# A change to a kernel

A Trainium2 kernel in raw Bass. Each change is traced through the code before it is run; then its result is given, and at the end why.

## The inputs

From the reference program:

~~~python
kernel_name = 'mk_early_fusion_d2_tok_img1024_r4_dbd7f9'
~~~

The reference program's inputs, by name, type and shape:

~~~text
x: float32 [16, 96, 96, 3]
txt: float32 [16, 77, 256]
L0_tok_W_proj: float32 [256, 768]
L0_tok_b_proj: float32 [256]
L0_tok_pos_emb: float32 [36, 256]
L0_attn_qkv_w: float32 [256, 768]
L0_attn_qkv_b: float32 [768]
L0_attn_out_w: float32 [256, 256]
L0_attn_out_b: float32 [256]
L0_ffn_up: float32 [8, 512, 256]
L0_ffn_gate: float32 [8, 512, 256]
L0_ffn_down: float32 [8, 256, 512]
L0_ffn_router: float32 [8, 256]
L0_ffn_w_up_s: float32 [512, 256]
L0_ffn_w_gate_s: float32 [512, 256]
L0_ffn_w_down_s: float32 [256, 512]
L1_attn_in_proj_w: float32 [512, 256]
L1_attn_in_proj_b: float32 [512]
L1_attn_conv_w: float32 [256, 1, 4]
L1_attn_conv_b: float32 [256]
L1_attn_x_proj_w: float32 [96, 256]
L1_attn_x_proj_b: float32 [96]
L1_attn_dt_proj_w: float32 [256, 64]
L1_attn_dt_proj_b: float32 [256]
L1_attn_A_log: float32 [1, 16]
L1_attn_D_param: float32 [256]
L1_attn_out_proj_w: float32 [256, 256]
L1_attn_out_proj_b: float32 [256]
L1_attn_skip_proj_w: float32 [256, 256]
L1_attn_skip_proj_b: float32 [256]
L1_ffn_clip_x: float32 [1]
L1_ffn_clip_down: float32 [1]
L1_ffn_w_gate: float32 [704, 256]
L1_ffn_w_up: float32 [704, 256]
L1_ffn_w_down: float32 [256, 704]
~~~

## The kernel

This version passes the check below. Parts that the changes do not touch are left out, as marked.

~~~python
from contextlib import ExitStack
import numpy as np
import concourse.bass as bass
from concourse import mybir
F32 = mybir.dt.float32
BF16 = mybir.dt.bfloat16
I32 = mybir.dt.int32
ALU = mybir.AluOpType
ACT = mybir.ActivationFunctionType
AX = mybir.AxisListType
P = 128
B, IMG, TXT, D = 16, 36, 77, 256
S = IMG + TXT
SROWS = S // 16 * 16
ATTN_LOADS = 9
T = B * S
KT = D // P
PATCH = 768
PK = PATCH // P
HEADS, HD = 16, 16
QUADS = HEADS // 4
HT8 = P // HD
EXPERTS, HID = 8, 512
HT = HID // P
EPS = 1e-5
LN_OPS, LN_VAR = 11, 7
CHOICE_OPS = 6
WORK = 9472
NEG = -1e30
UP, GATE, DOWN, EW = 0, KT * HID, 2 * KT * HID, 2 * KT * HID + HT * D
STATES, TAPS, RANK = 16, 4, 64
GB = 2
GROUPS = B // GB
N = GB * S
CHUNKS = STATES // 2
FFN, FT, FP = 704, 6, 128
FLAST = FFN - (FT - 1) * FP
# ... lines 38 to 43 stand in the diff
OPENING = 1
AT_SKIP = (3, 4)
FIRST_SEQS, OTHER_SEQS = slice(0, GB), slice(GB, B)
BUT_ONE_SEQS, ONE_SEQ = slice(0, B - 1), slice(B - 1, B)
ROUTER_BANKS = (0, 1, 3, 4)
TAIL_SEQS = 4
FIRST_TURNS = (2, 7)
EARLY_SEQS, LAST_SEQS = slice(0, B - GB), slice(B - GB, B)
FG = 4
ETILE = 128
ETILES = (T + EXPERTS * (ETILE - 1)) // ETILE
SLOTS = ETILES * ETILE
C_ID, C_MQ, C_UP = 0, 128, 128 + S
C_REP = C_UP + S
C_E8 = C_REP + 32
C_K128 = C_E8 + EXPERTS
NK128 = (T + ETILE - 1) // ETILE
C_TILE = C_K128 + NK128
C_RES = C_TILE + ETILES
C_RES8 = C_RES + EXPERTS * B
C_TOKEN = C_RES8 + EXPERTS
C_NOBODY = C_TOKEN + B
NCONST = C_NOBODY + 1
class Seq:
    def __init__(self, eng, sem, base=0):
        self.eng, self.sem, self.base, self.n = eng, sem, base, 0
    def done(self, instruction):
        instruction.then_inc(self.sem, 1)
        self.n += 1
    def wait(self):
        self.eng.wait_ge(self.sem, self.base + self.n)
    def step(self, instruction):
        self.done(instruction)
        self.wait()
def build(nc, a, out):
    ctx = ExitStack()
    with ctx:
        def sb(name, shape, dt=F32):
            return ctx.enter_context(nc.sbuf_tensor(name, shape, dt))
        def sem(name):
            return ctx.enter_context(nc.semaphore(name))
# ... lines 85 to 105 left out
        def view(store, at, shape, parts=P):
# ... lines 107 to 115 left out
            def take(self, shape, parts=P):
                v = view(self.store, self.at, shape, parts)
                self.at += int(np.prod(shape))
                assert self.at <= self.store.shape[1], self.at
                return v
        pl = Place(arena)
# ... lines 122 to 126 left out
        pl = Place(work)
# ... lines 128 to 154 left out
        pl = Place(work)
# ... lines 156 to 178 left out
        xg_named = [pl.take((D + 1,)) for _ in range(2)]
        xg = [t[:, 0:D] for t in xg_named]
        xgT = [pl.take((KT, ETILE)) for _ in range(2)]
        e_gate = [pl.take((HID,)) for _ in range(2)]
        e_h = [pl.take((HID,)) for _ in range(2)]
        e_hT = pl.take((HT, ETILE))
        e_y = [pl.take((D,)) for _ in range(2)]
        w_int = [pl.take((D // 2,), FP).bitcast(BF16) for _ in range(2)]
        slot_token = sb("slot_token", [P, ETILES], I32)
        apart = sb("apart", [P, ETILES])
        slots_in = nc.dram_tensor("slots_in", (SLOTS, D + 1), F32).ap()
        answers_e = nc.dram_tensor("answers_e", (T + SLOTS, D), F32).ap()
        pl = Place(sh_w)
        in_w = pl.take((KT, 2 * D))
        in_b = pl.take((2 * KT,))
        conv_w = pl.take((KT, TAPS))
        conv_b = pl.take((KT,))
        rank_w = pl.take((KT, RANK))
        rank_b = pl.take((1,), RANK)
        bc_w = pl.take((KT, 96))
        bc_b = pl.take((1,), 96)
        dt_w = pl.take((D,), RANK)
        dt_b = pl.take((KT,))
        a_neg = pl.take((STATES,))
        d_par = pl.take((KT,))
        out_w = pl.take((KT, D))
        skip_w = pl.take((KT, D))
        outskip_b = pl.take((D,), 2)
        c_rows = [nc.dram_tensor(f"c_rows{n}", (STATES, N), F32).ap() for n in range(2)]
        pl = Place(xT2_flat)
        conv_diag = pl.take((KT, TAPS, P))
        d_diag = pl.take((KT, P))
        pick = pl.take((32 * P // 2,), 96).bitcast(BF16).rearrange("p (j m) -> p j m", j=32)
        pl = Place(arena)
        xn3 = [pl.take((D,), S) for _ in range(GB)]
        x3T = [pl.take((KT, N)) for _ in range(2)]
        xpad = pl.take((KT, GB, TAPS - 1 + S))
        silu_res = [pl.take((KT, N)) for _ in range(2)]
        xc = [pl.take((KT, N)) for _ in range(2)]
        rankT = pl.take((N,), RANK)
# ... lines 219 to 225 stand in the diff
        delta = [pl.take((KT, N)) for _ in range(2)]
        dx = [pl.take((KT, N)) for _ in range(2)]
        drive = [pl.take((2, KT, N)) for _ in range(2)]
        state = [pl.take((2, KT, N)) for _ in range(2)]
        c_all = [pl.take((STATES, N)) for _ in range(2)]
        read = [pl.take((2, KT, N)) for _ in range(2)]
        yT = pl.take((KT, N))
        guq = sb("guq", [P, KT, 2 * FT * FP], BF16)
        gq, uq = guq[:, :, 0:FT * FP], guq[:, :, FT * FP:2 * FT * FP]
        dq = sb("dq", [FP, FT, D], BF16)
        wscale = sb("wscale", [P, 3, FT])
        winv = sb("winv", [P, 2 * FT])
        clips = sb("clips", [P, 2])
        clip_sig = sb("clip_sig", [P, 2])
        raw_gu = xn2_all[0:FP, :, 0:D]
        pl = Place(arena)
        hid = pl.take((FT, T), FP)
        f_gate = [pl.take((FG * S,), FP) for _ in range(4)]
        f_up = [pl.take((FG * S,), FP) for _ in range(2)]
        fmax = pl.take((FT * FG,), FP)
        amax = pl.take((1,))
        amax1 = pl.take((4,), 1)
        xscale = pl.take((2,))
        hscale = pl.take((2,))
        gscale = pl.take((FT,), FP)
        uscale = pl.take((FT,), FP)
        dscale = pl.take((D,))
        dcol = pl.take((KT,))
        diag_d = pl.take((KT, P))
        answer_f = [pl.take((D,), S) for _ in range(2)]
        xqf = [pl.take((4, D), S) for _ in range(2)]
        xqb = [pl.take((4 * D // 2,), S).bitcast(BF16).rearrange("p (b d) -> p b d", b=4) for _ in range(2)]
        xqT = pl.take((KT * T // 2,)).bitcast(BF16).rearrange("p (k t) -> p k t", k=KT)
        pl4 = Place(work)
        hq = pl4.take((FT * T // 2,), FP).bitcast(BF16).rearrange("p (m t) -> p m t", m=FT)
        const_in, tok_in, txt_in, attn_in = sem("const_in"), sem("tok_in"), sem("txt_in"), sem("attn_in")
        cast_done, pool_set = sem("cast_done"), sem("pool_set")
        tok_ps, tokT_ready, tokback_ps, img_ready = sem("tok_ps"), sem("tokT_ready"), sem("tokback_ps"), sem("img_ready")
        stats_done, dve_ln, act_ln = sem("stats_done"), sem("dve_ln"), sem("act_ln")
        xn_ready, xnT_ps, xT_ready = sem("xn_ready"), sem("xnT_ps"), sem("xT_ready")
        qk_ps, qk_ready, v_ps, v_ready = sem("qk_ps"), sem("qk_ready"), sem("v_ps"), sem("v_ready")
        score_ps, negmax_ready = sem("score_ps"), sem("negmax_ready")
        probsT_ps, probs_ready, av_ps = sem("probsT_ps"), sem("probs_ready"), sem("av_ps")
        attn_copied, attnT_ps, rsum_ready, attn_ready = sem("attn_copied"), sem("attnT_ps"), sem("rsum_ready"), sem("attn_ready")
        attn_nT_ps, attn_nT_ready = sem("attn_nT_ps"), sem("attn_nT_ready")
        oproj_ps, resid1_ready, bias_added = sem("oproj_ps"), sem("resid1_ready"), sem("bias_added")
        kz_ready, turned_dve, turned_act = sem("kz_ready"), sem("turned_dve"), sem("turned_act")
        out_done, token_kept = sem("out_done"), sem("token_kept")
        moe_in, experts_in, slots_zeroed = sem("moe_in"), sem("experts_in"), sem("slots_zeroed")
        xn2_ready, xn2T_ps, xT2_ready = sem("xn2_ready"), sem("xn2T_ps"), sem("xT2_ready")
        logits_ps, route, chosen_ready, counts_ps, slots_ready = (sem("logits_ps"), sem("route"), sem("chosen_ready"),
                                                                 sem("counts_ps"), sem("slots_ready"))
        sgate_ps, sup_ps, sgate_ready, sh_ready = sem("sgate_ps"), sem("sup_ps"), sem("sgate_ready"), sem("sh_ready")
        sdown_ps, sresid_ready = sem("sdown_ps"), sem("sresid_ready")
        scattered, xg_in, xgT_ps, xgT_ready = sem("scattered"), [sem("xg_in0"), sem("xg_in1")], sem("xgT_ps"), sem("xgT_ready")
        egate_ps, eup_ps, egate_ready, eh_ready = sem("egate_ps"), sem("eup_ps"), sem("egate_ready"), sem("eh_ready")
        ehT_ps, ehT_ready, ey_ps, ey_ready, ey_out = (sem("ehT_ps"), sem("ehT_ready"), sem("ey_ps"), sem("ey_ready"),
                                                     [sem("ey_out0"), sem("ey_out1")])
        ssm_in, aneg_done, diag_done, pick_done, pads_zero = (sem("ssm_in"), sem("aneg_done"), sem("diag_done"), sem("pick_done"),
                                                             sem("pads_zero"))
# ... lines 286 to 292 stand in the diff
        yT_ready, ssm_ps, resid3_ready = sem("yT_ready"), sem("ssm_ps"), sem("resid3_ready")
        pair_ready, decay_zero, shift_ready = sem("pair_ready"), sem("decay_zero"), sem("shift_ready")
        patch_in = [sem(f"patch_in{n}") for n in range(PK // 2)]
        clip_in, ffn_d_in = sem("clip_in"), sem("ffn_d_in")
        ffn_in, wq_step, wq_ready, wqT_ps, wqT_ready = sem("ffn_in"), sem("wq_step"), sem("wq_ready"), sem("wqT_ps"), sem("wqT_ready")
        f_step, xn4_ready, amax_ready, amaxT_ps, scale_ready, scale_ps = (sem("f_step"), sem("xn4_ready"), sem("amax_ready"),
                                                                      sem("amaxT_ps"), sem("scale_ready"), sem("scale_ps"))
        dscale_ready, dscaleT_ps, clip_exp = sem("dscale_ready"), sem("dscaleT_ps"), sem("clip_exp")
        xq_ready, xqT_ps, xqT_ready = sem("xq_ready"), sem("xqT_ps"), sem("xqT_ready")
        fgate_ps, fup_ps, fgate_ready = sem("fgate_ps"), sem("fup_ps"), sem("fgate_ready")
        hid_even, hid_odd, fup_ready = sem("hid_even"), sem("hid_odd"), sem("fup_ready")
        hmax_ready, hq_even, hq_odd, fdown_ps, fy_ready, final_ready = (sem("hmax_ready"), sem("hq_even"), sem("hq_odd"),
                                                                     sem("fdown_ps"), sem("fy_ready"), sem("final_ready"))
        fscale_ready = sem("fscale_ready")
        xmax_ready, xround, xclip, hround, hclip = sem("xmax_ready"), sem("xround"), sem("xclip"), sem("hround"), sem("hclip")
        gathered, resid2_ready = [sem(f"gathered{n}") for n in range(B // 4)], sem("resid2_ready")
        block = ctx.enter_context(nc.Block())
        @block.sync
        def _(sp):
            for part in range(PK // 2):
                k = slice(2 * part, 2 * part + 2)
                sp.dma_start(tok_w[:, k, :], a["tok_w"][:, k, :]).then_inc(patch_in[part], 16)
                sp.dma_start(patches[:, k, :], a["patches"][:, k, :]).then_inc(patch_in[part], 16)
            sp.dma_start(tok_bias, a["tok_b"]).then_inc(tok_in, 16)
            sp.dma_start(pos, a["pos"]).then_inc(tok_in, 16)
            sp.dma_start(const[:, :], a["const"]).then_inc(const_in, 16)
            sp.dma_start(resid[IMG:S, :, :], a["txt"].rearrange("b s d -> s b d")).then_inc(txt_in, 16)
            for dst, name in ((qk_w, "qk_w"), (qk_b, "qk_b"), (v_w, "v_w"), (o_w, "o_w"), (head_mask, "head_mask")):
                sp.dma_start(dst, a[name]).then_inc(attn_in, 16)
            for dst, name in ((v_b, "v_b"), (o_b, "o_b")):
                sp.dma_start(dst[0:SROWS], a[name].broadcast_to([SROWS, D])).then_inc(attn_in, 16)
                sp.dma_start(dst[SROWS:S], a[name]).then_inc(attn_in, 16)
            for c, name in enumerate(("clip_x", "clip_h")):
                sp.dma_start(clips[:, c:c + 1], a[name].broadcast_to([P, 1])).then_inc(clip_in, 16)
            for dst, name in ((router_w[:, :, :], "router_w"), (sh_w[:, :], "sh_w")):
                sp.dma_start(dst, a[name]).then_inc(moe_in, 16)
            sp.wait_ge(pool_set, 1)
            sp.wait_ge(cast_done, 4 + KT + 2)
            sp.dma_start(slots_in.rearrange("(t p) d -> p t d", p=P),
                         zero.unsqueeze(1).broadcast_to([P, ETILES, D + 1])).then_inc(slots_zeroed, 16)
            sp.wait_ge(tokback_ps, B // 2)
# ... lines 334 to 358 left out
                sp.wait_ge(ey_out[par], 16 * (ETILES // 2))
            for n in range(B // 4):
                theirs = answers_e[4 * n * S:4 * (n + 1) * S].rearrange("(b s) d -> s b d", s=S)
                for rows in (slice(0, SROWS), slice(SROWS, S)):
                    sp.dma_start(xn2[rows, 4 * n:4 * n + 4, :], theirs[rows]).then_inc(gathered[n], 16)
            for g in range(GROUPS):
                par = g % 2
                sp.wait_ge(proj_ready, 4 * g + 2)
                sp.dma_start(c_rows[par], bc[STATES:2 * STATES, :]).then_inc(c_out, 16)
                sp.wait_ge(c_out, 16 * (g + 1))
                if g >= 2:
                    sp.wait_ge(read_ready, CHUNKS * (g - 1) + 2)
                sp.dma_start(c_all[par], c_rows[par].unsqueeze(0).broadcast_to([P, STATES, N])).then_inc(c_in[par], 16)
            for n in range(B // 2):
                sp.wait_ge(final_ready, 2 * n + 2)
                for rows in (slice(0, SROWS), slice(SROWS, S)):
                    sp.dma_start(out[2 * n:2 * n + 2, rows].rearrange("b s d -> s b d"), resid[rows, 2 * n:2 * n + 2, :]).then_inc(out_done, 16)
            sp.wait_ge(out_done, 16 * B)
        def pool_attention(pool):
            def spread_keys(b):
                pool.wait_ge(qk_ready, b + 1)
                pool.tensor_tensor(kz, qkT[:, KT:2 * KT, :].unsqueeze(2).broadcast_to([P, KT, 2, S]),
                                   head_mask.unsqueeze(1).unsqueeze(3).broadcast_to([P, KT, 2, S]), ALU.mult).then_inc(kz_ready, 1)
            def add_bias(b):
                pool.wait_ge(xn_ready, b + 1)
                pool.wait_ge(kz_ready, b + 1)
                pool.tensor_tensor(resid[:, b, :], resid[:, b, :], o_b, ALU.add).then_inc(bias_added, 1)
                pool.wait_ge(bias_added, b + 1)
            pool.wait_ge(attn_in, ATTN_LOADS * 16)
            pool.wait_ge(pool_set, 7)
            with pool.Fori(0, B) as b:
                spread_keys(b)
                add_bias(b)
        def pool_ffn(pool):
            pool.sem_inc(hid_odd, 2)
            for i in range(1, FG * FT, 2):
                g, m = i // FT, i % FT
                pool.wait_ge(fgate_ready, i + 1)
                pool.wait_ge(fup_ready, i // 2 + 3)
                pool.tensor_tensor(hid[:, m, g * 4 * S:(g + 1) * 4 * S], f_up[i // 2 % 2], f_gate[i % 4], ALU.mult).then_inc(hid_odd, 1)
            for b in range(B):
# ... lines 400 to 421 stand in the diff
                    pool.wait_ge(read_used, k + 1)
                    pool.tensor_tensor(read[kp], state[kp], c_all[par][:, 2 * c:2 * c + 2, :].unsqueeze(2).broadcast_to([P, 2, KT, N]), ALU.mult)\
                        .then_inc(read_ready, 1)
                    if c < CHUNKS - 1:
# ... lines 426 to 433 stand in the diff
                    step(2 * i + 1 + half, 1 - half, 16 * i + 16 + 16 * half)
            step(GROUPS - 1, 1, 16 * (GROUPS // 2), more=False)
        @block.gpsimd
        def _(pool):
            pool.memset(zero[:, 0:D], 0.0).then_inc(pool_set, 1)
            pool.memset(onesf[:, :], 1.0).then_inc(pool_set, 1)
            pool.memset(round_at[:, 0:1], ROUND).then_inc(pool_set, 1)
            pool.memset(round_at[:, 1:2], -ROUND).then_inc(pool_set, 1)
            pool.memset(ones2[:, :], 1.0).then_inc(pool_set, 1)
            for half in vh:
                pool.memset(half, 1.0).then_inc(pool_set, 1)
            pool_attention(pool)
            pool.wait_ge(slots_zeroed, 16)
            pool.wait_ge(slots_ready, 1)
            pool.wait_ge(xn2_ready, B)
            for b in range(B):
                pool.indirect_dma_start(slots_in, bass.IndirectOffsetOnAxis(ap=slot[:, b:b + 1], axis=0), xn2_named[:, b, :], None).then_inc(scattered, 16)
            def keep_tokens(j):
                pool.wait_ge(xg_in[j % 2], 16 * (j // 2) + 16)
                named = xg_named[j % 2][:, D:D + 1]
                pool.tensor_scalar(apart[:, j:j + 1], named, float(T), float(P * j), ALU.is_ge, ALU.mult).then_inc(token_kept, 1)
                pool.wait_ge(token_kept, 3 * j + 1)
                pool.tensor_tensor(apart[:, j:j + 1], named, apart[:, j:j + 1], ALU.add).then_inc(token_kept, 1)
                pool.wait_ge(token_kept, 3 * j + 2)
                pool.tensor_copy(slot_token[:, j:j + 1], apart[:, j:j + 1]).then_inc(token_kept, 1)
            keep_tokens(0)
            keep_tokens(1)
            for j in range(ETILES):
                pool.wait_ge(ey_ready, j + 2)
                pool.wait_ge(token_kept, 3 * j + 3)
                pool.indirect_dma_start(answers_e, bass.IndirectOffsetOnAxis(ap=slot_token[:, j:j + 1], axis=0), e_y[j % 2], None)\
                    .then_inc(ey_out[j % 2], 16)
                if j + 2 < ETILES:
                    keep_tokens(j + 2)
            pool.memset(xpad, 0.0).then_inc(pads_zero, 1)
            pool_ssm(pool)
            pool_ffn(pool)
        def act_rstd(act, turn, seqs=slice(0, B), load=True):
            if load:
                act.preload_act_table_set("natural_log_exp_and_others")
            act.wait_ge(dve_ln, LN_OPS * turn + LN_VAR)
# ... lines 475 to 477 left out
        def act_attention(act):
            def turn_x(b):
                act.wait_ge(xnT_ps, b + 1)
                act.activation(xT, ps[:, 0, 0:KT * S].rearrange("p (k s) -> p k s", k=KT), ACT.Copy).then_inc(xT_ready, 1)
# ... lines 482 to 487 left out
            def turn_probs(b, r):
                act.wait_ge(probsT_ps, QUADS * b + r + 1)
                act.activation(probsT[:, r], ps[0:S, 3 + r, 0:4 * S].rearrange("p (j s) -> p j s", j=4), ACT.Copy).then_inc(turned_act, 1)
            def outputs(b):
                act.wait_ge(av_ps, b + 1)
                act.activation(attn, ps[:, 7, 0:QUADS * S].rearrange("p (r s) -> p r s", r=QUADS), ACT.Copy).then_inc(attn_copied, 1)
            def turn_back(b):
                act.wait_ge(attn_nT_ps, b + 1)
                act.activation(attn_nT, ps[:, 2, 0:KT * S].rearrange("p (k s) -> p k s", k=KT), ACT.Copy).then_inc(attn_nT_ready, 1)
            def step(b, back=True, more=True):
# ... lines 498 to 500 left out
                if more:
# ... lines 502 to 513 left out
            step(B - 1, more=False)
# ... lines 515 to 517 left out
        def act_tokens(act):
            for pair in range(B // 2):
                act.wait_ge(tokback_ps, pair + 1)
                act.activation(resid[0:IMG, 2 * pair:2 * pair + 2, :],
                               ps[0:IMG, 4 + pair % 4, :].rearrange("p (b d) -> p b d", b=2), ACT.Copy).then_inc(img_ready, 1)
        def act_router(act):
            for b in range(B):
# ... lines 525 to 527 left out
                act.activation(xT2[:, :, b * S:(b + 1) * S], ps[:, ROUTER_BANKS[b % 4], 0:KT * S].rearrange("p (k s) -> p k s", k=KT), ACT.Copy).then_inc(xT2_ready, 1)
# ... lines 529 to 535 left out
        def act_experts(act):
            def turn(j, par):
                act.wait_ge(xgT_ps, j + 1)
                act.activation(xgT[par], ps[:, 0, 0:KT * ETILE].rearrange("p (k s) -> p k s", k=KT), ACT.Copy).then_inc(xgT_ready, 1)
# ... lines 540 to 542 left out
            def hidden(j):
                act.wait_ge(ehT_ps, j + 1)
                act.activation(e_hT, ps[:, 5, :].rearrange("p (m s) -> p m s", m=HT), ACT.Copy).then_inc(ehT_ready, 1)
            for j, bank in enumerate(FIRST_TURNS):
                act.wait_ge(xgT_ps, j + 1)
                act.activation(xgT[j], ps[:, bank, 0:KT * ETILE].rearrange("p (k s) -> p k s", k=KT), ACT.Copy).then_inc(xgT_ready, 1)
# ... lines 549 to 568 left out
        def act_weights(act, w):
            act.wait_ge(wqT_ps, w + 1)
            act.activation(guq[:, :, bass.ds(w * FP, FP)], psb(7)[:, 0:KT * FP].rearrange("p (k i) -> p k i", k=KT), ACT.Copy).then_inc(wqT_ready, 1)
        def act_weights_down(act):
            for n in range(FT // 2):
                act.wait_ge(wqT_ps, 2 * FT + n + 1)
                for m in range(2 * n, 2 * n + 2):
                    rows = slice(0, FP if m < FT - 1 else FLAST)
                    last = act.activation(dq[rows, m, :], ps[rows, 1 + n, m % 2 * D:(m % 2 + 1) * D], ACT.Copy)
                last.then_inc(wqT_ready, 1)
        def act_ffn(act):
# ... lines 580 to 585 left out
            def turn_x(g):
                for k in range(KT):
                    act.wait_ge(xqT_ps, KT * g + k + 1)
                    act.activation(xqT[:, k, g * 4 * S:(g + 1) * 4 * S].rearrange("p (b s) -> p b s", b=4),
                                   psb(2 * (g % 2) + k)[:, 0:4 * S4].rearrange("p (b s) -> p b s", b=4)[:, :, 0:S], ACT.Copy).then_inc(xqT_ready, 1)
# ... lines 591 to 598 left out
            for i in range(FG * FT):
# ... lines 600 to 603 left out
                if i % 2 == 1:
                    act.wait_ge(fup_ps, i + 1)
                    act.activation(f_up[i // 2 % 2], ps[0:FP, 2 * pair + 1, 0:4 * S], ACT.Copy, scale=uscale[:, m:m + 1]).then_inc(fup_ready, 1)
# ... lines 607 to 611 left out
            for piece in range(B // 2):
                if piece + 1 < B // 2:
                    round_hid(piece + 1)
                if piece % 2 == 1:
                    act.wait_ge(hclip, piece + 1)
                    cols = slice(2 * piece * S, (2 * piece + 2) * S)
                    act.activation(hq[:, :, cols], hid[:, :, cols], ACT.Identity, bias=round_at[0:FP, 1:2]).then_inc(hq_odd, 1)
        def act_ssm(act):
            def turn(g, par):
                act.wait_ge(x3T_ps, g + 1)
                act.activation(x3T[par], ps[:, 0, 0:KT * N].rearrange("p (k s) -> p k s", k=KT), ACT.Copy).then_inc(x3T_ready, 1)
            def normalise(g):
                for r in range(GB):
                    b = GB * g + r
                    act.activation(xn3[r], resid[:, b, :], ACT.Identity, bias=shift[:, bass.ds(b, 1)],
                                   scale=rstd[:, bass.ds(b, 1)]).then_inc(xn3_ready, 1)
            def pad(g):
                act.wait_ge(xin_ps, g + 1)
                for m in range(KT):
                    act.activation(xpad[:, m, :, TAPS - 1:], ps[:, 1, m * N:(m + 1) * N].rearrange("p (b s) -> p b s", b=GB),
                                   ACT.Identity, bias=in_b[:, m:m + 1]).then_inc(xpad_ready, 1)
            def silus(g, par, first=False):
                if first:
                    act.preload_act_table_set("silu_and_others")
                act.wait_ge(res_ps, g + 1)
                if not first:
                    act.wait_ge(conv_ps, g + 1)
                    act.wait_ge(yT_ready, g)
                for m in range(KT):
                    act.activation(silu_res[par][:, m, :], ps[:, 0, m * N:(m + 1) * N], ACT.Silu, bias=in_b[:, KT + m:KT + m + 1])\
                        .then_inc(res_ready, 1)
                if first:
                    act.wait_ge(conv_ps, g + 1)
                for m in range(KT):
                    act.activation(xc[par][:, m, :], ps[:, 1, m * N:(m + 1) * N], ACT.Silu, bias=conv_b[:, m:m + 1])\
                        .then_inc(xc_ready, 1)
                act.preload_act_table_set("natural_log_exp_and_others")
            def projections(g, par, first=False):
                act.wait_ge(proj_ps, g + 1)
                if not first:
                    act.wait_ge(c_out, 16 * g)
# ... lines 653 to 658 stand in the diff
                for m in range(KT):
                    q.done(act.activation(sp_abs[:, m, :], ps[:, 1, m * N:(m + 1) * N], ACT.Abs, bias=dt_b[:, m:m + 1]))
                for m in range(KT):
                    q.done(act.activation(sp_relu[:, m, :], ps[:, 1, m * N:(m + 1) * N], ACT.Relu, bias=dt_b[:, m:m + 1]))
                q.wait()
                q.step(act.activation(sp_abs, sp_abs, ACT.Exp, scale=-1.0))
                act.activation(sp_abs, sp_abs, ACT.Ln, bias=1.0).then_inc(softplus_ready, 1)
            def decays(g, c, par, first=False):
                k = g * CHUNKS + c
                if c == 0:
                    act.wait_ge(delta_ready, g + 1)
                for n in range(2):
                    if not first:
                        act.wait_ge(state_ready, 2 * k + n + 1)
                    act.activation(decay_ps(n)[:, :, 1:], delta[par].rearrange("p k (b s) -> p (k b) s", b=GB)[:, :, 1:],
                                   ACT.Exp, scale=a_neg[:, 2 * c + n:2 * c + n + 1]).then_inc(decay_ready, 1)
            def step(g, par, more=True, before=True, turn_next=True):
                for c in range(CHUNKS):
                    if c < CHUNKS - 1:
                        decays(g, c + 1, par)
                    elif more:
                        decays(g + 1, 0, 1 - par)
                    if not before and c == OPENING:
                        pad(1)
                    if more:
                        if c == AT_SILU:
                            silus(g + 1, 1 - par)
                        if c == AT_RANK_OUT:
# ... lines 687 to 692 stand in the diff
                        if c == AT_NORMALISE:
                            normalise(g + 2)
                        if c == AT_TURN:
                            turn(g + 2, par)
                        if c == AT_PAD:
                            pad(g + 2)
            act.wait_ge(pads_zero, 1)
            turn(0, 0)
            pad(0)
            silus(0, 0, first=True)
# ... lines 703 to 708 stand in the diff
            act.wait_ge(shift_ready, 1)
            step(0, 0, before=False)
            with act.Fori(0, (GROUPS - 4) // 2) as i:
                for half in range(2):
                    step(2 * i + 1 + half, 1 - half)
            step(GROUPS - 3, 1)
            step(GROUPS - 2, 0, turn_next=False)
            step(GROUPS - 1, 1, more=False, turn_next=False)
        @block.scalar
        def _(act):
            act_tokens(act)
            act_rstd(act, 0)
            act.wait_ge(clip_in, 2 * 16)
            act.activation(clip_sig[:, :], clips[:, :], ACT.Exp, scale=-1.0).then_inc(clip_exp, 1)
            act_attention(act)
            act_router(act)
            act_shared(act)
            act_experts(act)
            act_weights_down(act)
            act_rstd(act, 3, FIRST_SEQS)
            act_ssm(act)
            act_rstd(act, 6, LAST_SEQS, load=False)
            act_ffn(act)
        def dve_layernorm(dve, turn, seqs=slice(0, B)):
            q = Seq(dve, dve_ln, LN_OPS * turn)
            me, qe, mo, qo = (stats[:, seqs, k] for k in (1, 2, 4, 5))
            q.done(dve.tensor_tensor(lnt[:, 0, seqs], me, mo, ALU.add))
            q.done(dve.tensor_tensor(lnt[:, 1, seqs], me, mo, ALU.subtract))
            q.done(dve.tensor_tensor(lnt[:, 2, seqs], qe, qo, ALU.add))
            q.wait()
            q.done(dve.tensor_scalar(mean[:, seqs], lnt[:, 0, seqs], 0.5, None, ALU.mult))
            q.done(dve.tensor_scalar(lnt[:, 2, seqs], lnt[:, 2, seqs], 1.0 / D, EPS, ALU.mult, ALU.add))
            q.step(dve.tensor_tensor(lnt[:, 1, seqs], lnt[:, 1, seqs], lnt[:, 1, seqs], ALU.mult))
            q.step(dve.scalar_tensor_tensor(out=lnt[:, 2, seqs], in0=lnt[:, 1, seqs], scalar=0.25, in1=lnt[:, 2, seqs], op0=ALU.mult, op1=ALU.add))
            assert q.n == LN_VAR
            dve.wait_ge(act_ln, 2 * turn + 2)
            y, v, t = lnt[:, 3, seqs], lnt[:, 2, seqs], lnt[:, 4, seqs]
            q.step(dve.tensor_tensor(t, y, y, ALU.mult))
            q.step(dve.tensor_tensor(t, t, v, ALU.mult))
            q.step(dve.tensor_scalar(t, t, -0.5, 1.5, ALU.mult, ALU.add))
            q.step(dve.tensor_tensor(rstd[:, seqs], y, t, ALU.mult))
# ... lines 750 to 774 left out
        def dve_attention(dve):
            def normalise(b, first=False):
                if not first:
                    dve.wait_ge(xnT_ps, b)
                dve.tensor_scalar(xn, resid[:, b, :], mean[:, bass.ds(b, 1)], rstd[:, bass.ds(b, 1)], ALU.subtract, ALU.mult).then_inc(xn_ready, 1)
# ... lines 780 to 842 left out
        def dve_xn2(dve, b):
            dve.tensor_scalar(xn2[:, b, :], resid[:, b, :], mean[:, b:b + 1], rstd[:, b:b + 1], ALU.subtract, ALU.mult).then_inc(xn2_ready, 1)
# ... lines 845 to 859 left out
        def dve_slots(dve):
# ... lines 861 to 870 left out
            q.done(dve.tensor_tensor(ebase, esum, ecount, ALU.subtract))
            q.done(dve.tensor_tensor(summed, summed, total, ALU.subtract))
# ... lines 873 to 935 left out
        def dve_weights(dve, w, par):
# ... lines 937 to 945 left out
            dve.tensor_scalar(w_int[par], raw, ROUND, None, ALU.subtract).then_inc(wq_ready, 1)
        def dve_weights_down(dve):
# ... lines 948 to 956 left out
            dve.tensor_scalar(raw_d, raw_d, ROUND, None, ALU.subtract).then_inc(wq_ready, 1)
        def dve_xn4(dve, b):
            dve.tensor_scalar(xn2[:, b, :], resid[:, b, :], mean[:, b:b + 1], rstd[:, b:b + 1],
                              ALU.subtract, ALU.mult).then_inc(xn4_ready, 1)
            dve.wait_ge(xn4_ready, b + 1)
            dve.tensor_reduce(lnt[:, 5, b:b + 1], xn2[:, b, :], AX.X, ALU.max, apply_absolute_value=True).then_inc(xmax_ready, 1)
        def dve_ffn(dve):
# ... lines 964 to 983 left out
            for g in range(FG):
# ... lines 985 to 989 left out
                dve.tensor_scalar(xqb[g % 2], xqf[g % 2], ROUND, None, ALU.subtract).then_inc(xq_ready, 1)
# ... lines 991 to 1023 left out
            for piece in range(B // 2):
# ... lines 1025 to 1027 left out
                if piece % 2 == 0:
                    dve.wait_ge(hclip, piece + 1)
                    dve.tensor_scalar(hq[:, :, 2 * piece * S:(2 * piece + 2) * S], h, ROUND, None, ALU.subtract).then_inc(hq_even, 1)
# ... lines 1031 to 1043 left out
        def dve_ssm(dve):
# ... lines 1045 to 1057 left out
            def normalise(g):
                for r in range(GB):
                    b = GB * g + r
                    dve.tensor_scalar(xn3[r], resid[:, b, :], mean[:, bass.ds(b, 1)], rstd[:, bass.ds(b, 1)],
                                      ALU.subtract, ALU.mult).then_inc(xn3_ready, 1)
            def steps(g, par):
                dve.wait_ge(softplus_ready, g + 1)
                dve.wait_ge(xc_ready, KT * g + KT)
                dve.tensor_tensor(delta[par], sp_relu, sp_abs, ALU.add).then_inc(delta_ready, 1)
                dve.wait_ge(delta_ready, g + 1)
                dve.tensor_tensor(dx[par], delta[par], xc[par], ALU.mult).then_inc(dx_ready, 1)
            def drives(g, c, par):
                k, kp = g * CHUNKS + c, c % 2
                dve.wait_ge(b_ps, k + 1)
                if c == 0:
                    dve.wait_ge(dx_ready, g + 1)
# ... lines 1074 to 1076 left out
            def scans(g, c):
                k, kp = g * CHUNKS + c, c % 2
# ... lines 1079 to 1084 left out
            def gate(g, par):
                dve.wait_ge(read_used, CHUNKS * (g + 1) + 2)
# ... lines 1087 to 1095 left out
            def step(g, par, more=True, before=True, turn_next=True):
                for c in range(CHUNKS):
# ... lines 1098 to 1103 left out
                    if more and c == AT_STEPS:
                        steps(g + 1, 1 - par)
                    if not more:
# ... lines 1107 to 1130 left out
            step(GROUPS - 1, 1, more=False, turn_next=False)
# ... lines 1132 to 1166 left out
        def pe_attention(pe):
# ... lines 1168 to 1185 left out
            def scores(b, first=False):
                pe.wait_ge(kz_ready, b + 1)
                for t in range(KT):
                    for r in range(QUADS):
                        if t == 0 and not first:
                            pe.wait_ge((turned_dve, turned_act)[r // 2], 2 * (b - 1) + r % 2 + 1)
                        rows = slice(32 * r, 32 * r + 32)
# ... lines 1193 to 1202 left out
            def weighted(b, par):
# ... lines 1204 to 1206 left out
                for r in range(QUADS):
                    for j in range(4):
                        c = slice(32 * j, 32 * j + 32)
# ... lines 1210 to 1229 left out
            def step(b, par, back=True, more=True, first_back=False):
# ... lines 1231 to 1233 left out
                if more:
                    turn_x(b + 1)
                turn_probs(b, 0)
                if more:
# ... lines 1238 to 1242 left out
                if more:
# ... lines 1244 to 1261 left out
            step(B - 1, 1, more=False)
# ... lines 1263 to 1398 left out
        def pe_ffn(pe):
# ... lines 1400 to 1435 left out
            for b in range(B):
# ... lines 1437 to 1439 left out
                for m in range(FT):
                    rows = slice(0, FP if m < FT - 1 else FLAST)
                    last = pe.matmul(ps[0:S, b % 4, 0:D], hq[rows, m, b * S:(b + 1) * S], dq[rows, m, :], start=m == 0, stop=m == FT - 1)
                last.then_inc(fdown_ps, 1)
        def pe_ssm(pe):
            def turn(g, first=False):
                pe.wait_ge(xn3_ready, GB * g + GB)
                if not first:
                    pe.wait_ge(proj_ready, 4 * g)
                for k in range(KT):
                    for r in range(GB):
                        last = pe.transpose(ps[:, 0, k * N + r * S:k * N + (r + 1) * S], xn3[r][:, k * P:(k + 1) * P], ident[0:S, 0:S])
                last.then_inc(x3T_ps, 1)
            def project_in(g, par, half, first=False):
                pe.wait_ge(x3T_ready, g + 1)
                if not first:
                    pe.wait_ge(softplus_ready, g)
                for m in range(half * KT, half * KT + KT):
                    for k in range(KT):
                        last = pe.matmul(ps[:, 1 - m // KT, m % KT * N:(m % KT + 1) * N], in_w[:, k, m * P:(m + 1) * P], x3T[par][:, k, :],
                                         start=k == 0, stop=k == KT - 1, skip_group_check=True)
                    if m % KT == KT - 1:
                        last.then_inc((xin_ps, res_ps)[m // KT], 1)
            def convolve(g):
                pe.wait_ge(xpad_ready, KT * g + KT)
                for m in range(KT):
                    for t in range(TAPS):
                        last = pe.matmul(ps[:, 1, m * N:(m + 1) * N], conv_diag[:, m, t, :], xpad[:, m, :, t:t + S],
                                         start=t == 0, stop=t == TAPS - 1, skip_group_check=True)
                last.then_inc(conv_ps, 1)
            def project_x(g, par):
                pe.wait_ge(xc_ready, KT * g + KT)
                pe.wait_ge(res_ready, KT * g + KT)
                for w, rows, at in ((rank_w, RANK, 0), (bc_w, 96, N)):
                    for k in range(KT):
                        last = pe.matmul(ps[0:rows, 0, at:at + N], w[:, k, :], xc[par][:, k, :], start=k == 0, stop=k == KT - 1,
                                         skip_group_check=True)
                last.then_inc(proj_ps, 1)
            def project_dt(g):
                pe.wait_ge(proj_ready, 4 * g + 1)
                for m in range(KT):
                    last = pe.matmul(ps[:, 1, m * N:(m + 1) * N], dt_w[:, m * P:(m + 1) * P], rankT, start=True, stop=True, skip_group_check=True)
                last.then_inc(dt_ps, 1)
# ... lines 1483 to 1489 stand in the diff
                    last = pe.matmul(ps[:, 2 + kp, n * N:(n + 1) * N], pick[:, 2 * c + n, :], bc3[par], start=True, stop=True, skip_group_check=True)
                last.then_inc(b_ps, 1)
            def reduce(g, c, par):
                k, kp = g * CHUNKS + c, c % 2
                if c == 0:
                    pe.wait_ge(yT_ready, g + 1)
                    for m in range(KT):
                        pe.matmul(ps[:, 6, m * N:(m + 1) * N], d_diag[:, m, :], xc[par][:, m, :], start=m == 0, stop=False,
                                  skip_group_check=True)
                if c < CHUNKS - 1:
                    pe.wait_ge(pair_ready, (CHUNKS - 1) * g + c + 1)
                    pe.matmul(ps[:, 6, 0:KT * N], ident, read[kp][:, 0].rearrange("p k s -> p (k s)"), start=False,
                              stop=False, skip_group_check=True).then_inc(read_used, 1)
                else:
                    pe.wait_ge(read_ready, k + 3)
                    for n in range(2):
                        last = pe.matmul(ps[:, 6, 0:KT * N], ident, read[kp][:, n].rearrange("p k s -> p (k s)"), start=False,
                                         stop=n == 1, skip_group_check=True)
                    last.then_inc(read_used, 1)
            def skip(g, par, r):
                if r == 0:
                    pe.matmul(ps[0:S, 7, 0:GB * D].rearrange("p (b d) -> p b d", b=GB), ones2[:, 0:S],
                              outskip_b.unsqueeze(1).broadcast_to([2, GB, D]), start=True, stop=False, skip_group_check=True)
                for k in range(KT):
                    pe.matmul(ps[0:S, 7, r * D:(r + 1) * D], x3T[par][:, k, r * S:(r + 1) * S], skip_w[:, k, :], start=False,
                              stop=False, skip_group_check=True)
            def project_out(g):
                pe.wait_ge(yT_ready, g + 2)
                for r in range(GB):
                    for k in range(KT):
                        last = pe.matmul(ps[0:S, 7, r * D:(r + 1) * D], yT[:, k, r * S:(r + 1) * S], out_w[:, k, :], start=False,
                                         stop=k == KT - 1, skip_group_check=True)
                last.then_inc(ssm_ps, 1)
            def step(g, par, more=True, before=True, turn_next=True):
                for c in range(CHUNKS):
                    if c < CHUNKS - 1:
                        spread(g, c + 1, par)
                    elif more:
                        spread(g + 1, 0, 1 - par)
                    if not before and c <= OPENING:
                        project_in(1, 1, c)
                    if c == 0 and before:
                        reduce(g - 1, CHUNKS - 1, 1 - par)
                    if more:
# ... lines 1534 to 1546 left out
                    if more and c == AT_RANK:
# ... lines 1548 to 1569 left out
            step(GROUPS - 1, 1, more=False, turn_next=False)
            reduce(GROUPS - 1, CHUNKS - 1, 1)
# ... lines 1572 to 1650 left out
~~~

## The check

Each version is built for the chip and then run in the instruction-level simulator with its race detector on. The run must end, and the outputs must be finite and agree with the reference within bounds. A version can fail by a data race, a semaphore race, a deadlock, NaN or inf, wrong values, a read of memory that it has not written, or a refusal by the build. The simulator fills memory that was never written with NaN and refuses most reads of bytes that still belong to an earlier tile. The race detector takes semaphore waits and drains, with what follows from them, as order. Queue order serves between TensorE's matmuls and transposes, except in the row-tile case below; on another engine it does not order a compute instruction's write after an earlier compute instruction's read, whatever the distance. It also counts as data races, when nothing orders them, two engines on one PSUM bank and 32-partition quadrant, reads included; two matmuls from different row tiles of one tiling mode into one bank and quadrant; and two Pool instructions in which different Q7 cores both read or both write the same 16 partitions, the cores being counted from each operand's start partition. A wait on an engine's compute instruction covers its earlier compute instructions. Most reads of SBUF or PSUM bytes last written under another tensor's name are refused, padding included.

## Change 1, to the kernel above

~~~diff
--- before.py
+++ after.py
@@ -38,6 +38,7 @@
 QMAX = 127.0
 ROUND = 1.5 * 2.0 ** 23
 S4 = S + S % 2
+AT_REST, AT_MID, AT_LOW = 4, 5, 6
 AT_CONV, AT_SILU, AT_RANK, AT_RANK_OUT, AT_DT, AT_SOFTPLUS, AT_STEPS = 0, 1, 2, 3, 4, 4, 5
 AT_GATE, AT_OUT, AT_RESID = 1, 1, 2
 AT_NORMALISE, AT_TURN, AT_IN, AT_PAD = 4, 5, 6, 7
@@ -219,7 +220,6 @@
         bc = pl.take((N,), 96)
         bc_rest = pl.take((N,), 96)
         bc_hi = pl.take((N // 2,), 96).bitcast(BF16)
-        bc_mid = pl.take((N // 2,), 96).bitcast(BF16)
         bc3 = [pl.take((N // 2,), 96).bitcast(BF16) for _ in range(2)]
         sp_abs = pl.take((KT, N))
         sp_relu = pl.take((KT, N))
@@ -286,7 +286,7 @@
         xn3_ready, x3T_ps, x3T_ready, xin_ps, res_ps = sem("xn3_ready"), sem("x3T_ps"), sem("x3T_ready"), sem("xin_ps"), sem("res_ps")
         xpad_ready, res_ready, conv_ps, xc_ready = sem("xpad_ready"), sem("res_ready"), sem("conv_ps"), sem("xc_ready")
         proj_ps, proj_ready, dt_ps, softplus_ready = sem("proj_ps"), sem("proj_ready"), sem("dt_ps"), sem("softplus_ready")
-        sp_step, bc_step, bc3_ready, delta_ready, dx_ready = (sem("sp_step"), sem("bc_step"), sem("bc3_ready"), sem("delta_ready"),
+        sp_step, bc_rest_ready, bc_mid_ready, bc3_ready, delta_ready, dx_ready = (sem("sp_step"), sem("bc_rest_ready"), sem("bc_mid_ready"), sem("bc3_ready"), sem("delta_ready"),
                                                               sem("dx_ready"))
         b_ps, decay_ready, c_out, c_in = sem("b_ps"), sem("decay_ready"), sem("c_out"), [sem("c_in0"), sem("c_in1")]
         drive_ready, state_ready, read_ready, read_used = sem("drive_ready"), sem("state_ready"), sem("read_ready"), sem("read_used")
@@ -400,22 +400,23 @@
                 pool.wait_ge(fy_ready, b + 1)
                 pool.tensor_tensor(resid[:, b, :], resid[:, b, :], answer_f[b % 2], ALU.add).then_inc(final_ready, 1)
         def pool_ssm(pool):
-            def split(g, par):
+            low = slice(64, 96)
+            def without_high(g):
                 pool.wait_ge(proj_ready, 4 * g + 4)
-                mid, low = slice(32, 64), slice(64, 96)
-                pool.tensor_tensor(bc_rest[low, :], bc[low, :], bc_hi[low, :], ALU.subtract).then_inc(bc_step, 1)
-                pool.tensor_tensor(bc_mid[low, :], bc[low, :], bc_hi[low, :], ALU.subtract).then_inc(bc_step, 1)
-                pool.tensor_tensor(bc3[par][mid, :], bc[mid, :], bc_hi[mid, :], ALU.subtract).then_inc(bc3_ready, 1)
-                pool.wait_ge(bc_step, 2 * g + 2)
-                pool.tensor_tensor(bc3[par][low, :], bc_rest[low, :], bc_mid[low, :], ALU.subtract).then_inc(bc3_ready, 1)
+                pool.tensor_tensor(bc_rest, bc, bc_hi, ALU.subtract).then_inc(bc_rest_ready, 1)
+            def without_mid(g, par):
+                pool.wait_ge(bc_mid_ready, g + 1)
+                pool.tensor_tensor(bc3[par][low, :], bc_rest[low, :], bc3[par][low, :], ALU.subtract).then_inc(bc3_ready, 1)
             def step(g, par, c_loads, more=True):
                 for c in range(CHUNKS):
                     k = g * CHUNKS + c
                     kp = c % 2
-                    if more and c == 5:
+                    if more and c == AT_REST:
+                        without_high(g + 1)
+                    if more and c == AT_LOW:
                         pool.wait_ge(pair_ready, (CHUNKS - 1) * g + c)
-                        split(g + 1, 1 - par)
-                        pool.wait_ge(bc3_ready, 2 * g + 4)
+                        without_mid(g + 1, 1 - par)
+                        pool.wait_ge(bc3_ready, g + 2)
                     if c == 0:
                         pool.wait_ge(c_in[par], c_loads)
                     pool.wait_ge(state_ready, 2 * k + 4)
@@ -426,8 +427,9 @@
                         pool.wait_ge(read_ready, k + 3)
                         pool.tensor_tensor(read[kp][:, 0], read[kp][:, 0], read[kp][:, 1], ALU.add).then_inc(pair_ready, 1)
             pool.wait_ge(pads_zero, 1)
-            split(0, 0)
-            pool.wait_ge(bc3_ready, 2)
+            without_high(0)
+            without_mid(0, 0)
+            pool.wait_ge(bc3_ready, 1)
             step(0, 0, 16)
             with pool.Fori(0, (GROUPS - 2) // 2) as i:
                 for half in range(2):
@@ -653,6 +655,10 @@
                 act.activation(rankT, ps[0:RANK, 0, 0:N], ACT.Identity, bias=rank_b).then_inc(proj_ready, 1)
                 for dst, rows in ((bc, 96), (bc_hi, 96), (bc3[par], 32)):
                     act.activation(dst[0:rows, :], ps[0:rows, 0, N:2 * N], ACT.Identity, bias=bc_b[0:rows, :]).then_inc(proj_ready, 1)
+            def middle(g, par):
+                act.wait_ge(bc_rest_ready, g + 1)
+                act.activation(bc3[par][32:64, :], bc_rest[32:64, :], ACT.Copy)
+                act.activation(bc3[par][64:96, :], bc_rest[64:96, :], ACT.Copy).then_inc(bc_mid_ready, 1)
             def softplus(g):
                 q = Seq(act, sp_step, 5 * g)
                 act.wait_ge(dt_ps, g + 1)
@@ -687,6 +693,8 @@
                             projections(g + 1, 1 - par)
                         if c == AT_SOFTPLUS:
                             softplus(g + 1)
+                        if c == AT_MID:
+                            middle(g + 1, 1 - par)
                     elif c == 3:
                         act_rstd(act, 5, EARLY_SEQS, load=False)
                     if turn_next:
@@ -703,6 +711,7 @@
             act_rstd(act, 4, OTHER_SEQS, load=False)
             projections(0, 0, first=True)
             softplus(0)
+            middle(0, 0)
             turn(1, 1)
             act.wait_ge(aneg_done, 2)
             decays(0, 0, 0, first=True)
@@ -1483,7 +1492,7 @@
             def spread(g, c, par):
                 k, kp = g * CHUNKS + c, c % 2
                 if c == 0:
-                    pe.wait_ge(bc3_ready, 2 * g + 2)
+                    pe.wait_ge(bc3_ready, g + 1)
                     pe.wait_ge(proj_ready, 4 * g + 4)
                 pe.wait_ge(drive_ready, k + 1)
                 for n in range(2):
~~~

### Trace

1. The hunks, in the diff's order.
   - Constants `AT_REST, AT_MID, AT_LOW = 4, 5, 6` are added.
   - `bc_mid` (N//2 = 113 words on 96 partitions) leaves the arena, so `bc3` and everything placed after it move down 452 bytes.
   - Semaphore `bc_step` goes; `bc_rest_ready` and `bc_mid_ready` come.
   - Pool `split` becomes `without_high` (all 96 rows of `bc_rest`) and `without_mid` (rows 64:96 of `bc3[par]`, in place). They are called at c=4 and c=6, where `split` ran at c=5. `bc3_ready` now counts 1 per group.
   - The Pool prologue calls both for group 0 and waits `bc3_ready` 1.
   - ACT gains `middle`: two Copies from `bc_rest` into `bc3[par]` rows 32:64 and 64:96.
   - ACT calls `middle(g + 1, 1 - par)` at c=5 and `middle(0, 0)` after `softplus(0)`.
   - PE `spread` waits `bc3_ready` at `g + 1`.

2. Values. Before, rows 32:64 of `bc3` held bf16(bc − hi), and rows 64:96 held (bc − hi) minus its bf16 rounding. Now `bc_rest` = bc − hi in fp32, ACT rounds rows 32:64 into `bc3`, and rows 64:96 get the same rounding. Pool then computes `bc_rest[low, :] - bc3[par][low, :]` into the same place. In-place input and output share one access pattern, element by element. The three parts are the same numbers, assuming the same rounding on both engines.

3. First writes. `without_high` reads rows 0:96 of `bc` and `bc_hi`, and both are written for 96 rows: `for dst, rows in ((bc, 96), (bc_hi, 96), (bc3[par], 32))`. Its wait `proj_ready, 4 * g + 4` is 4 for g=0, after all four increments. Rows 32:64 of `bc3` are written by the first Copy, rows 64:96 by the second. No byte is read unwritten.

4. Semaphore counts. Group 0 gives `bc_rest_ready` 1, `bc_mid_ready` 1, `bc3_ready` 1. In step g the work is for g+1: ACT waits `bc_rest_ready` g+2, Pool waits `bc_mid_ready` g+2 and then `bc3_ready` g+2. PE `spread(g + 1, 0)` waits g+2. For g=3 these are all 5; for g=6, the last with `more`, all 8. Pool steps are 0, then 1..6 in three Fori trips, then 7. ACT steps are 0, then 1..4 in two trips, then 5, 6, 7. Each side issues groups 0..7. Each new semaphore has one incrementing engine.

5. Is the unsignalled first Copy in `middle` covered? The second Copy carries `bc_mid_ready`, and under the check a wait on an engine's compute instruction covers its earlier compute instructions. Pool waits it before incrementing `bc3_ready`, so PE sees rows 32:64 through Pool.

6. Can `bc_rest` be overwritten while still read? `without_high(g+1)` follows `without_mid(g)`. Before that, Pool waited `bc_mid_ready` g+1, which finishes ACT's reads of group g, and afterwards `bc3_ready` g+1, which finishes its own. Both reads precede the write by a semaphore.

7. Can `projections(g+1)` overwrite `bc` or `bc_hi` under Pool's read for g? ACT ran `middle(g)` earlier, with `act.wait_ge(bc_rest_ready, g + 1)`, which completes that read. The DMA read of `bc` keeps its `c_out` wait.

8. Can `middle(g+1)` overwrite `bc3[1-par]` while PE reads group g−1? The last such read is `spread(g-1, 7)`, in PE step g−1 at c=6. ACT has already waited `proj_ps` g+2 in `projections(g+1)`, and PE issues `project_x(g+1)` in step g, after it. Pool's older write there is behind `bc_rest_ready` g+2. Pool's new write is behind `bc_mid_ready`.

9. Pool cores. `without_mid` starts at partition 64, so its core 0 handles partitions 64 to 79, where an instruction starting at 0 uses core 4. The Trainium skill says consecutive Pool instructions are no barrier between the cores. In step g at c=6, `pool.wait_ge(pair_ready, (CHUNKS - 1) * g + c)` asks 7g+6. Seven pairs come from each earlier group and six from c=0..5, so the wait reaches the pair add of c=5, the immediately preceding Pool instruction. After `without_mid`, `bc3_ready` g+2 is waited before the next multiply. In the prologue, `pads_zero` covers the memset; ACT waited `bc_rest_ready` 1 before `bc_mid_ready` 1, so `without_high(0)` is finished too. At c=4 `without_high` starts at partition 0 like its neighbours, giving equal core mapping.

10. Can the new round trip lock? Pool at c=4 waits for ACT's projections at c=3, which follow `decays(g, 4)`, needing `state_ready` 16g+8+n+1. Pool's own wait `2 * k + 4` puts that at the scan of chunk 3, for which Pool has done its waits already. `proj_ps` comes from PE at `AT_RANK` 2. ACT at c=5 first runs `decays(g, 6)`, reaching back to chunk 5's scan, and `softplus` at c=4. That `softplus` needs `project_dt`, which needs `proj_ready`, not `bc3_ready`. Pool blocks for `middle` only at c=6, with chunks 0..5 done. In ACT's c=5 list, `middle` stands before `turn`, so it does not wait on `x3T_ps`. PE's wait for `bc3_ready` g+2 stands at c=7, after its c=4 work.

11. Prologue cycle? `middle(0)` now follows `softplus(0)`, which waits `dt_ps` 1. A PE prologue issuing `spread(0, 0)` before `project_dt(0)` would stop; those lines are left out. The printed steady state puts dt at c=4 and spread of the next group at c=7, and nothing printed suggests the other order.

12. The moved layout. `take` counts words, so everything stays 4-byte aligned, and bf16 views stay paired. The arena shrinks in use. By addition, `c_all` moves from words 11146–18378 to 11033–18265, and `read` follows to 20073. The later `gscale`, `xqf` and `xqT` lie at 13593–19511, inside those two areas both before and after; `hid` reaches 10848, inside `state` in both. No new pairing of phases shows.

13. Legality. ACT Copy reads fp32 SBUF and writes bf16 SBUF at partitions 32 and 64, 32 rows each. Pool's mixed fp32 and bf16 subtract was there before, and no operand is in PSUM. The net growth is one semaphore.

14. Weighing. No fault is found. The riskiest access is the in-place Pool write of `bc3[par][low, :]` from partition 64. It is closed by the `pair_ready` wait in front, `bc_mid_ready` for ACT's data and `pool.wait_ge(bc3_ready, g + 2)` behind. The remaining doubt is the unseen PE prologue of step 11. The forecast is a pass.

Verdict before the run: it passes the check (chance of passing: 85 in 100).

### Result

The version passed the check. It also gave the right result on a Trainium2 chip.

## Why change 1 passed

A near version failed with a data race:

~~~text
RaceCondition: Serialization hazard (Pool instruction with Q7 core 4 reading SBUF partitions 64-79 then Pool instruction with Q7 core 0 reading SBUF partitions 64-79): the earlier instruction is Pool instruction #180 and engine Pool is only synchronized with Pool instructions through #179 when the current instruction issues; two Q7 cores both reading, or both writing, the same 16 SBUF partitions at the same time can corrupt data and hang the Pool engine (seen on trn2 hardware). Make the Pool engine wait for the earlier instruction's completion before it issues the current one.
Earlier instruction:
[cut]
~~~

From that version to this one:

~~~diff
--- before.py
+++ after.py
@@ -415,5 +415,7 @@
                         without_high(g + 1)
                     if more and c == AT_LOW:
+                        pool.wait_ge(pair_ready, (CHUNKS - 1) * g + c)
                         without_mid(g + 1, 1 - par)
+                        pool.wait_ge(bc3_ready, g + 2)
                     if c == 0:
                         pool.wait_ge(c_in[par], c_loads)
@@ -428,4 +430,5 @@
             without_high(0)
             without_mid(0, 0)
+            pool.wait_ge(bc3_ready, 1)
             step(0, 0, 16)
             with pool.Fori(0, (GROUPS - 2) // 2) as i:
~~~

The riskiest place is `without_mid`, which Pool runs between its ordinary reads. Its operands begin at partition 64, so core 0 serves partitions 64-79. A Pool instruction that begins at 0 serves them with core 4. The check's count of cores from each operand's start partition and the message give the rule: two cores both reading, or both writing, the same 16 partitions need the earlier instruction's completion first.

At c=6 the Pool instruction just before is c=5's pair add, `pool.tensor_tensor(read[kp][:, 0], ...)`. The wait in `without_mid`, on `bc_mid_ready`, reaches Pool through ACT's wait on `bc_rest_ready`, hence back to `without_high` at c=4, and no printed wait of ACT's reaches a later Pool instruction. It does not cover that add.

The line that does is `pool.wait_ge(pair_ready, (CHUNKS - 1) * g + c)`, 7g+6: seven adds for each earlier group and six for c=0 to 5. The near version lacked it, and its message has core 4 reading, then core 0 reading, with Pool synchronized only through #179. Likely #180 is that add and #179 the multiply that `pool.wait_ge(read_ready, k + 3)` covers.

`pool.wait_ge(bc3_ready, g + 2)` guards the opposite order, core 0 then core 4, before c=6's multiply. Removing it alone: not run.

The trace in hindsight. Step 9 decided it: it named the core mismatch and the waits on both sides of `without_mid`, and recounted 7g+6 correctly. The counts in steps 4, 10 and 12 hold: 5 at g=3, 8 at g=6, `read` ending at word 20073.

Step 11 rested on the left-out PE prologue, and step 8's claim that PE issues `project_x(g+1)` in step g on a left-out call. Step 2 assumed equal rounding on both engines. The passing run settles the prologue order, and that the values stay within the bounds. The separate chip run gave the right result too, though it does not prove every wait necessary.

To carry over. When a Pool compute instruction starting at partition 64 is moved among ones starting at 0, check that a Pool wait covers the exact instruction before it and that another covers it before the next. A wait met through another engine may reach only an older Pool instruction.
